# A change to a kernel

A Trainium2 kernel in raw Bass. Each change is traced through the code before it is run; then its result is given, and at the end why.

## The inputs

From the reference program:

~~~python
kernel_name = 'mk_vit_tower_postln_d1_tok_img1024_r4_1ee1a2'
~~~

The reference program's inputs, by name, type and shape:

~~~text
x: float32 [64, 3, 96, 96]
L0_tok_W: float32 [256, 768]
L0_tok_b: float32 [256]
L0_tok_cls_token: float32 [1, 1, 256]
L0_tok_pos_enc: float32 [1, 37, 256]
L0_attn_W_in: float32 [1024, 256]
L0_attn_conv_w: float32 [512, 1, 4]
L0_attn_conv_b: float32 [512]
L0_attn_W_x: float32 [33, 512]
L0_attn_W_dt: float32 [512, 1]
L0_attn_b_dt: float32 [512]
L0_attn_A_log: float32 [512, 16]
L0_attn_D_param: float32 [512]
L0_attn_W_out: float32 [256, 512]
L0_ffn_gate_w: float32 [32, 256]
L0_ffn_expert_gate: float32 [32, 128, 256]
L0_ffn_expert_up: float32 [32, 128, 256]
L0_ffn_expert_down: float32 [32, 256, 128]
L0_ffn_shared_gate_w: float32 [128, 256]
L0_ffn_shared_up_w: float32 [128, 256]
L0_ffn_shared_down_w: float32 [256, 128]
~~~

## The kernel

This version passes the check below. Parts that the changes do not touch are left out, as marked.

~~~python
from contextlib import ExitStack
import concourse.bass as bass
from concourse import mybir
F32 = mybir.dt.float32
BF16 = mybir.dt.bfloat16
I32 = mybir.dt.int32
U32 = mybir.dt.uint32
ALU = mybir.AluOpType
ACT = mybir.ActivationFunctionType
AX = mybir.AxisListType
P = 128
IMAGES, CHANNELS, SIDE, PATCH = 64, 3, 96, 16
GRID = SIDE // PATCH
PATCHES = GRID * GRID
TOKENS = PATCHES + 1
ROWS_ALL = IMAGES * TOKENS
FEATS = CHANNELS * PATCH * PATCH
DM, DI, STATES, TAPS = 256, 512, 16, 4
EXPERTS, TOPK, GROUPS, TOPG, HID = 32, 8, 8, 4, 128
PER_GROUP = EXPERTS // GROUPS
TI = 6
TILES = -(-IMAGES // TI)
N = TI * TOKENS
HALF = N // 2
NP = TI * PATCHES
KF, KM, KI = FEATS // P, DM // P, DI // P
FIRST_IMAGES = IMAGES - (TILES - 1) * TI
ROWS = 2 * STATES
SPLIT = 3 * ROWS
SPLITS = 4
BLOCKS = (ROWS_ALL * TOPK + EXPERTS * (P - 1)) // P
ROW = DM + EXPERTS
EW = 3 * DM
ARENA = EXPERTS * EW
# ... lines 35 to 41 stand in the diff
SCATTERS = (0, 0, 1, 1, 1, 0, 1, 1, 2, 3, 2, 2, 1, 1, 0, 0)
SCATTERS_LAST = (0, 0, 2, 2, 1, 1, 1, 2, 2, 1, 2, 1, 1, 0, 0, 0)
MAGIC = float(2 ** 23)
AHEAD = XG - 3
AT_BASE, AT_ADD, AT_STATS, AT_SHIFT, AT_OUT, AT_SEND = -1, 5, 17, 23, 24, 28
LAST_ROWS = tuple((b, TOPK - 1 - j) for j in range(3) for b in range(2)) + tuple((b, k) for b in range(2) for k in (4, 3, 2, 1, 0))
LAST_HALF = 11
LOGITS = 2 * N
EPS = 1e-5
SMALL = 2.0 ** -11
def images(t):
    return FIRST_IMAGES if t == 0 else TI
def width(t):
    return TOKENS * images(t)
def half(t):
    return width(t) // 2
def row0(t):
    return 0 if t == 0 else FIRST_IMAGES * TOKENS + N * (t - 1)
def scatter_rows(t):
    return -(-half(t) // 16) * 16
def blocks_by(t):
    return ((row0(t) + width(t)) * TOPK + EXPERTS * (P - 1)) // P
def pieces_of(t):
    cut = half(t) // 16 * 16
    return (0, cut), (cut, half(t))
def token_rows(rows, t):
    return rows[row0(t):row0(t) + width(t), :].rearrange("(b p) d -> p b d", b=2)
def cut(buf, t, c=KI):
    return buf[:, 0:c * width(t)].rearrange("p (c n) -> p c n", c=c)
def build(nc, x, w_tok, b_tok, cls_tok, pos, w_in_x, w_in_z, conv_w, conv_b, w_x, w_dt, b_dt, a_log, d_par, w_out,
          gate_w, experts, shared, out, pool_rows, y_rows, bases):
    with ExitStack() as ctx:
# ... lines 74 to 77 left out
        def sem(name):
            return ctx.enter_context(nc.semaphore(name))
# ... lines 80 to 95 left out
        drive = [carve(KI * N) for _ in range(DRIVES)]
        state = [carve(KI * N) for _ in range(2)]
        read = [carve(KI * N) for _ in range(3)]
        b_row = [carve(N) for _ in range(B_ROWS)]
# ... lines 100 to 119 left out
        before = sb("before", [P, P])
# ... lines 121 to 133 left out
        delta, du = [delta_even, delta_odd], [du_even, du_odd]
# ... lines 135 to 205 left out
        BC = [ps("BC0"), ps("BC1")]
# ... lines 207 to 209 left out
        PX, PG, PH, PY = Y, BC, D, [F, K]
        def pair(bank, t):
            return bank[:, 0:2 * width(t)].rearrange("p (c n) -> p c n", c=2)
# ... lines 213 to 226 left out
        cleared = sem("cleared")
        posb_step = sem("posb_step")
        columns_done = sem("columns_done")
        aexp_done = sem("aexp_done")
        inw4_done = sem("inw4_done")
        mixer_setup = sem("mixer_setup")
        filled = sem("filled")
        tok_done = sem("tok_done")
        h0_done = sem("h0_done")
        conv_done = sem("conv_done")
        conv_tanh = sem("conv_tanh")
        x2_done = sem("x2_done")
        dt_done = sem("dt_done")
        rows_done = sem("rows_done")
        bc_split = sem("bc_split")
        dt_taken = sem("dt_taken")
        soft_exp = sem("soft_exp")
        small_done = sem("small_done")
        series_done = sem("series_done")
        product_done = sem("product_done")
        soft_ln = sem("soft_ln")
        soft_sum = sem("soft_sum")
        delta_done = sem("delta_done")
        du_done = sem("du_done")
        bc_done = sem("bc_done")
# ... lines 252 to 258 stand in the diff
        y_added = sem("y_added")
        z_done = sem("z_done")
        z_tanh = sem("z_tanh")
        z2_done = sem("z2_done")
        gated_done = sem("gated_done")
        mixed = sem("mixed")
        stats_done = sem("stats_done")
        mv_done = sem("mv_done")
        refine_step = sem("refine_step")
        rstd_done = sem("rstd_done")
        h1_done = sem("h1_done")
        h1t_done = sem("h1t_done")
        h1t_copied = sem("h1t_copied")
        logits_done = sem("logits_done")
        ex_taken = sem("ex_taken")
        ex_done = sem("ex_done")
        route_step = sem("route_step")
        route_gate = sem("route_gate")
        chosen_done = sem("chosen_done")
        winv_done = sem("winv_done")
        weights_done = sem("weights_done")
        shared_gu = sem("shared_gu")
        shared_tanh = sem("shared_tanh")
        shared_act = sem("shared_act")
        shared_hid = sem("shared_hid")
        shared_out = sem("shared_out")
# ... lines 285 to 312 left out
        hidt_done = sem("hidt_done")
        hidt_copied = sem("hidt_copied")
        down_done = sem("down_done")
        ys_done = sem("ys_done")
        written = [sem(f"written{q}") for q in range(YS)]
        base_in = [sem(f"base_in{q}") for q in range(TOT)]
        gathered = [sem(f"gathered{k}") for k in range(TOPK)]
        gathered_last = [sem(f"gathered_last{k}") for k in range(TOPK)]
        summed = sem("summed")
        ostats_done = sem("ostats_done")
        omv_done = sem("omv_done")
        oeps_done = sem("oeps_done")
        opow_done = sem("opow_done")
        oshift_done = sem("oshift_done")
        out_done = sem("out_done")
        out_sent = [sem(f"out_sent{q}") for q in range(TOT)]
        EMBED_LOADS = [(posb[:], pos), (tokb[:], b_tok), (clsb[:], cls_tok)]
        CONV_LOADS = [(inw_x, w_in_x), (convw, conv_w.broadcast_to([P, TAPS, DI])),
                      (bias, conv_b.broadcast_to([SPLIT, DI]))]
        MIXER_LOADS = [(inw_z[:], w_in_z), (alog[:], a_log), (xw_raw[:], w_x), (dpar[:], d_par), (dt_scale[:], w_dt),
                       (dt_bias[:], b_dt)]
        LATER_LOADS = [(outw[:], w_out), (gatew[:], gate_w), (sharedw[:], shared)]
        CLEARED = 10
        ROUTE = 12
        REFINE = 3
# ... lines 338 to 347 stand in the diff
            nc.gpsimd.tensor_scalar(var_eps[0:h], mv[0:h, :, 1], EPS, None, ALU.add).then_inc(step, 1)
            nc.gpsimd.tensor_scalar(shift[0:h], mv[0:h, :, 0], -1.0, None, ALU.mult).then_inc(step, 1)
            pool.wait_ge(step, done - 1)
            nc.gpsimd.tensor_tensor(rstd[0:h], var_eps[0:h], minus_half[0:h], ALU.pow).then_inc(step, 1)
            pool.wait_ge(step, done)
            nc.gpsimd.tensor_tensor(shift[0:h], shift[0:h], rstd[0:h], ALU.mult).then_inc(ready, 1)
        def rank_bank(t):
            return K if t < TILES - 1 else F
        def both(buf, h):
            return buf[0:h, None, :].broadcast_to([h, 2, EXPERTS])
        block = ctx.enter_context(nc.Block())
        @block.sync
        def _(sp):
            sp.dma_start(tokw, w_tok).then_inc(tokw_in, 16)
            sp.dma_start(cut_patches(patches, 0), x[0][:, :, 0:PATCHES * images(0)]).then_inc(patches_in, 16)
            for to, of in EMBED_LOADS:
                sp.dma_start(to, of).then_inc(embed_in, 16)
            for to, of in CONV_LOADS:
                sp.dma_start(to, of).then_inc(conv_in, 16)
            for to, of in MIXER_LOADS:
                sp.dma_start(to, of).then_inc(mixer_in, 16)
            for to, of in LATER_LOADS:
                sp.dma_start(to, of).then_inc(later_in, 16)
            def load_patches(n):
                sp.wait_ge(tok_done, KM * n)
# ... lines 373 to 381 left out
            for f in range(FILLS):
                lo, hi = f * whole, BLOCKS if f == FILLS - 1 else (f + 1) * whole
                sp.dma_start(pool_rows[lo * P:hi * P, :].rearrange("(b p) d -> p b d", p=P),
                             filler[:, None, :].broadcast_to([P, hi - lo, ROW])).then_inc(filled, 16)
# ... lines 386 to 391 left out
            sp.wait_ge(du_done, TILES)
# ... lines 393 to 437 left out
        def _(pool):
# ... lines 439 to 504 left out
                nc.gpsimd.tensor_tensor(slot1[0:h], slot1[0:h], chosen[0:h], ALU.mult).then_inc(slots_done, 1)
                assert done[0] == ALLOC * (t + 1)
                yield
            def close(t):
                done = [HOT * t]
                def in_turn(ins):
                    done[0] += 1
                    ins.then_inc(hot_step, 1)
                    pool.wait_ge(hot_step, done[0])
                end = ends[(t + 1) % 2]
                in_turn(nc.gpsimd.tensor_scalar(opened[:], fresh[:], 0.0, None, ALU.is_gt))
                in_turn(nc.gpsimd.tensor_tensor(opened[:], opened[:], off_diff[:], ALU.mult))
                in_turn(nc.gpsimd.tensor_tensor(old_off[:], old_off[:], opened[:], ALU.subtract))
                in_turn(nc.gpsimd.tensor_tensor(past[:], block_no[:], both(end, P), ALU.subtract))
                in_turn(nc.gpsimd.tensor_scalar(past[:], past[:], 0.0, None, ALU.is_ge))
                in_turn(nc.gpsimd.tensor_tensor(past_sum[:], past_sum[:], past[:], ALU.add))
            def rows_ready(t):
                if t == 0:
                    pool.wait_ge(filled, 16 * FILLS)
                pool.wait_ge(h1_done, t + 1)
                pool.wait_ge(weights_done, t + 1)
                pool.wait_ge(slot_ready, t + 1)
            def scatter(t, b, k, landed):
                q, r = t % 2, scatter_rows(t)
                nc.gpsimd.indirect_dma_start(
                    out=pool_rows, out_offset=bass.IndirectOffsetOnAxis(ap=slot_of[q][0:r, b, k:k + 1], axis=0),
# ... lines 531 to 543 stand in the diff
                pool.wait_ge(soft_sum, n + 1)
                nc.gpsimd.tensor_tensor(cut(small, n), cut(small, n), cut(series, n), ALU.mult).then_inc(product_done, 1)
            def refine_mixed(t):
                pool.wait_ge(mv_done, t + 1)
                if t > 0:
                    pool.wait_ge(h1_done, t)
                refine(pool, half(t), refine_step, REFINE * (t + 1), rstd_done)
            def pieces(i, s):
                t, n = i - 1, i + 1
                back, mix, front = i >= 1, 0 <= i < TILES, n < TILES
                first, second = ALLOCATE if front else ALLOCATE_LAST
                if back and mix and s == first:
                    allocating[0] = allocation(t)
                if back and mix and s in (first, second):
                    next(allocating[0])
                if i >= 2 and mix:
                    of = SCATTERS if front else SCATTERS_LAST
                    for at in range(sum(of[:s]), sum(of[:s + 1])):
                        if at == 0:
                            rows_ready(i - 2)
                        scatter(i - 2, at // TOPK, at % TOPK, scattered[i % 2])
                if back and front and s == 15:
                    close(t)
            allocating = [None]
            for i in range(-1, TILES):
                for s in range(STATES):
                    g = STATES * i + s
                    if i >= 1 and s == 5:
# ... lines 572 to 578 stand in the diff
            for at in range(2 * TOPK):
                if at == EARLY_SCATTERS:
                    pool.wait_ge(last_eps, 1)
                    nc.gpsimd.tensor_tensor(rstd[0:HALF], var_eps[0:HALF], minus_half[0:HALF], ALU.pow).then_inc(last_root, 1)
                scatter(TILES - 2, at // TOPK, at % TOPK, scattered[(TILES - 2) % 2])
            rows_ready(TILES - 1)
            for k in reversed(range(TOPK)):
                for b in range(2):
                    scatter(TILES - 1, b, k, scattered_last[k])
            def gather(t, k, b, landed):
                r = scatter_rows(t)
                nc.gpsimd.indirect_dma_start(
                    out=gat[0:r, k, b, :], out_offset=None, in_=y_rows[0:(blocks_by(t) - k) * P, :],
                    in_offset=bass.IndirectOffsetOnAxis(ap=slot_all[0:r, t, b, k:k + 1], axis=0)).then_inc(landed, 16)
            def root(n, h, b):
                pool.wait_ge(oeps_done, n + 1)
                nc.gpsimd.tensor_tensor(rstd[0:h, b], var_eps[0:h, b], minus_half[0:h, b], ALU.pow).then_inc(opow_done, 1)
            def blocks_written(t, k):
                n = blocks_by(t) - k
                for q in range(YS) if k == TOPK - 1 else [(n - 1) % YS]:
                    pool.wait_ge(written[q], 16 * ((n - 1 - q) // YS + 1))
            pool.wait_ge(all_slots, TILES)
            for t in range(TILES - 1):
                for j in range(TOPK):
                    k = TOPK - 1 - j
                    blocks_written(t, k)
                    if t > 0:
# ... lines 606 to 622 left out
        def _(pe):
# ... lines 624 to 634 left out
            def convolve(n, c, k):
# ... lines 636 to 641 left out
                w = width(n)
# ... lines 643 to 653 left out
            def project_dt(n):
# ... lines 655 to 657 left out
                w = width(n)
                for c in range(KI):
                    mm = nc.tensor.matmul(F[:, 0:w], dtw[:, c, :], cut(x2[n % 2], n)[:, c, :], start=(c == 0), stop=(c == KI - 1))
                mm.then_inc(dt_done, 1)
            def project_bc(n):
                if n > 1:
                    pe.wait_ge(base_done, n - 1)
                w = width(n)
                for c in range(KI):
                    mm = nc.tensor.matmul(K[0:SPLIT, N:N + w], xw[:, c].rearrange("p a b -> p (a b)"), cut(x2[n % 2], n)[:, c, :],
                                          start=(c == 0), stop=(c == KI - 1))
                mm.then_inc(rows_done, 1)
            def project_z(i, b):
                if b == 1:
                    pe.wait_ge(z2_done, 2 * i + 1)
                else:
                    if i > 0:
                        pe.wait_ge(rank_taken, i)
                    else:
                        pe.wait_ge(mixer_in, 16 * len(MIXER_LOADS))
                    if i + 1 < TILES:
                        pe.wait_ge(bc_split, SPLITS * (i + 1) + 2)
                w = width(i)
                for c in range(2):
                    for k in range(KM):
                        at = 2 * b + c
                        mm = nc.tensor.matmul(K[:, c * w:(c + 1) * w].rearrange("p (a t) -> p a t", t=TOKENS),
                                              inw_z[:, k, at * P:(at + 1) * P], h0[i % 3][:, k, 0:images(i), :],
                                              start=(k == 0), stop=(k == KM - 1))
                mm.then_inc(z_done, 1)
            def spread(g):
                if (g + 1) % STATES == 0 and g + 1 < STATES * TILES:
# ... lines 690 to 697 stand in the diff
                    if 0 <= state_ < STATES * TILES:
                        i, s = divmod(state_, STATES)
                        w = width(i)
                        mm = nc.tensor.matmul(BC[g % 2][:, j * N:j * N + w], sel[:, STATES * j + s, :], bc_rows[i % 2][:, 0:w],
                                              start=True, stop=True)
                mm.then_inc(bc_done, 1)
            def add_x(i):
                w = width(i)
                for c in range(KI):
                    mm = nc.tensor.matmul(Y[c // 2][:, (c % 2) * w:(c % 2 + 1) * w], diag_d[:, c, :], cut(x2[i % 2], i)[:, c, :],
                                          start=False, stop=False, skip_group_check=True)
                mm.then_inc(x_added, 1)
            def add_up(g):
                i, s = divmod(g, STATES)
                if s == 0 and i > 0:
                    pe.wait_ge(gated_done, 2 * i)
                pe.wait_ge(read_done, g + 1)
                w = 2 * width(i)
                for j in range(2):
                    mm = nc.tensor.matmul(Y[j][:, 0:w], ident[:], read[g % 3][:, j * w:(j + 1) * w], start=(s == 0),
                                          stop=(s == STATES - 1), skip_group_check=True)
                mm.then_inc(y_added, 1)
            def add_tokens(t):
                h, a = half(t), images(t) // 2
                pe.wait_ge(z2_done, 2 * t + 2)
# ... lines 723 to 727 left out
            def project_out(t, b):
# ... lines 729 to 734 left out
                for c in range(KI):
                    mm = nc.tensor.matmul(to, cut(gated, t)[:, c, b * h:(b + 1) * h], outw[:, c, :], start=False, stop=(c == KI - 1),
                                          skip_group_check=True)
                mm.then_inc(mixed, 1)
            def turn_h1(t):
                h, w = half(t), width(t)
# ... lines 741 to 746 left out
            def route(t):
                h = half(t)
                pe.wait_ge(h1t_copied, t + 1)
                for b in range(2):
                    for k in range(KM):
                        mm = nc.tensor.matmul(K[0:h, LOGITS + b * EXPERTS:LOGITS + (b + 1) * EXPERTS], cut(h1t, t, KM)[:, k, b * h:(b + 1) * h],
                                              gatew[:, k, :], start=(k == 0), stop=(k == KM - 1))
                mm.then_inc(logits_done, 1)
            def shared_gate_up(t):
                w = width(t)
                if t == TILES - 1:
                    pe.wait_ge(ex_done, t + 1)
                for g in range(2):
                    for k in range(KM):
                        mm = nc.tensor.matmul(K[:, g * w:(g + 1) * w], sharedw[:, k * DM + g * P:k * DM + (g + 1) * P],
                                              cut(h1t, t, KM)[:, k, :], start=(k == 0), stop=(k == KM - 1))
# ... lines 763 to 785 left out
            def pieces(i, s):
                t, n = i - 1, i + 1
                back, mix, front = i >= 1, 0 <= i < TILES, n < TILES
                if front and s == 0:
                    for k in range(KM):
                        convolve(n, 1, k)
                if i == TILES - 1 and s == 2:
                    add_x(i)
                if back and s == 0:
                    add_tokens(t)
                if back and s in (2, 3):
                    project_out(t, s - 2)
                if front and s in (4, 5):
                    convolve(n, 2, s - 4)
                if back and s == 6:
                    turn_h1(t)
                if back and s == 7:
                    route(t)
                    if mix:
                        shared_gate_up(t)
                if front and s in (7, 8):
                    convolve(n, 3, s - 7)
                if back and not mix and s == 8:
                    shared_gate_up(t)
                if back and mix and s == 9:
                    shared_down(t)
                if front and s == 10:
                    project_dt(n)
                if back and s == (10 if mix else 11):
                    rank_chosen(t)
                if front and s == 10:
                    project_bc(n)
                if mix and s in (12, 14):
                    project_z(i, (s - 12) // 2)
                if i + 2 < TILES:
                    if s in (11, 13):
                        project_patches(i + 2, (s - 11) // 2)
                    if s in (14, 15):
                        convolve(i + 2, 0, s - 14)
                if 0 <= i < TILES - 1 and s == 13:
                    add_x(i)
# ... lines 827 to 831 left out
            for i in range(-1, TILES + 1):
                for s in range(STATES):
# ... lines 834 to 836 left out
                    pieces(i, s)
# ... lines 838 to 889 left out
        def _(act):
            act.wait_ge(pick_step, 2)
            nc.scalar.activation(sel[:], pick[:, :, None].broadcast_to([SPLIT, ROWS, P]), ACT.Copy).then_inc(sel_done, 1)
# ... lines 893 to 896 left out
            def tanh_conv(n, b):
# ... lines 898 to 901 left out
                nc.scalar.activation(cut(half_tanh, n)[:, 2 * b:2 * b + 2, :], pair(F, n), ACT.Tanh, scale=0.5).then_inc(conv_tanh, 1)
            def tanh_gate(i, b):
# ... lines 904 to 906 left out
                nc.scalar.activation(cut(tanh_z, i)[:, 2 * b:2 * b + 2, :], pair(K, i), ACT.Tanh, scale=0.5).then_inc(z_tanh, 1)
            def take_dt(n, c):
                if c == 0:
                    act.wait_ge(dt_done, n + 1)
                    if n > 0:
                        act.wait_ge(du_done, n)
                nc.scalar.activation(cut(soft, n)[:, c, :], F[:, 0:width(n)], ACT.Abs, scale=dt_scale[:, c:c + 1], bias=dt_bias[:, c:c + 1])
                last = nc.scalar.activation(cut(delta[n % 2], n)[:, c, :], F[:, 0:width(n)], ACT.Relu, scale=dt_scale[:, c:c + 1],
                                            bias=dt_bias[:, c:c + 1])
                if c == KI - 1:
                    last.then_inc(dt_taken, 1)
            def split(n, part):
                w, at, rows = width(n), SPLITS * n, bc_rows[n % 2]
                if part == 0:
                    act.wait_ge(rows_done, n + 1)
                    if n > 1:
                        act.wait_ge(bc_done, STATES * (n - 1) + 1)
                    nc.scalar.activation(rows[:, 0:w], K[0:SPLIT, N:N + w], ACT.Copy).then_inc(bc_split, 1)
                    return
                act.wait_ge(bc_split, at + 2)
                nc.scalar.activation(mid[:, 0:w], rest[:, 0:w], ACT.Copy)
                nc.scalar.activation(rows[ROWS:2 * ROWS, 0:w], rest[ROWS:2 * ROWS, 0:w], ACT.Copy).then_inc(bc_split, 1)
            def softplus_exp(n):
                act.wait_ge(dt_taken, n + 1)
                nc.scalar.activation(cut(soft, n), cut(soft, n), ACT.Exp, scale=-1.0).then_inc(soft_exp, 1)
            def softplus_series(n):
                act.wait_ge(small_done, n + 1)
                nc.scalar.activation(cut(series, n), cut(small, n), ACT.Identity, scale=-0.5, bias=one_col[:]).then_inc(series_done, 1)
            def softplus_ln(n):
                act.wait_ge(soft_exp, n + 1)
                nc.scalar.activation(cut(half_tanh, n), cut(soft, n), ACT.Ln, bias=one_col[:]).then_inc(soft_ln, 1)
# ... lines 938 to 946 stand in the diff
                    act.wait_ge(scan_done, 2 * (g - 1) + b + 1)
                elif b == 0:
                    act.wait_ge(mixer_setup, 1)
                if s == 0 and b == 0:
                    act.wait_ge(delta_done, i + 1)
                w = width(i)
                for c in range(2):
                    last = nc.scalar.activation(
                        D[b][:, c * w:(c + 1) * w].rearrange("p (a t) -> p a t", t=TOKENS)[:, :, 1:TOKENS],
                        cut(delta[i % 2], i)[:, 2 * b + c, :].rearrange("p (a t) -> p a t", t=TOKENS)[:, :, 1:TOKENS],
                        ACT.Exp, scale=aneg[:, s, 2 * b + c:2 * b + c + 1])
                last.then_inc(decay_done, 1)
            def normalise(t):
                h, q = half(t), t % 2
                act.wait_ge(rstd_done, t + 1)
                if t >= 2:
                    act.wait_ge(scattered[q], scattered_by(t - 2))
                elif t == 0:
                    act.wait_ge(cleared, CLEARED)
                for b in range(2):
                    last = nc.scalar.activation(hrow[q][0:h, b, 0:DM], K[0:h, b * DM:(b + 1) * DM], ACT.Identity,
                                                scale=rstd[0:h, b:b + 1], bias=shift[0:h, b:b + 1])
                last.then_inc(h1_done, 1)
            def copy_h1t(t):
                act.wait_ge(h1t_done, t + 1)
                if t > 0:
                    act.wait_ge(shared_gu, t)
                nc.scalar.activation(cut(h1t, t, KM), pair(K, t), ACT.Copy).then_inc(h1t_copied, 1)
# ... lines 975 to 985 left out
            def shared_gate(t):
# ... lines 987 to 989 left out
                nc.scalar.activation(tanh_s[:, 0:width(t)], K[:, 0:width(t)], ACT.Tanh, scale=0.5).then_inc(shared_tanh, 1)
            def take_ranks(t):
# ... lines 992 to 997 left out
                nc.scalar.activation(rank[0:h], K[0:h, 0:2 * EXPERTS].rearrange("p (b e) -> p b e", b=2), ACT.Copy)
                nc.scalar.activation(count[:], K[:, 2 * EXPERTS:3 * EXPERTS], ACT.Copy).then_inc(rank_taken, 1)
            def slot_numbers(t):
# ... lines 1001 to 1004 left out
                elif t == 0:
                    act.wait_ge(ints_step, 9)
                nc.scalar.activation(slot_of[t % 2][0:h], slot8[0:h], ACT.Copy).then_inc(slot_ready, 1)
                nc.scalar.activation(slot_all[0:h, t], slot8[0:h], ACT.Copy).then_inc(all_slots, 1)
            def weights(t):
                h = half(t)
                act.wait_ge(winv_done, t + 1)
                for b in range(2):
                    last = nc.scalar.activation(hrow[t % 2][0:h, b, DM:ROW], wsel[0:h, b, :], ACT.Copy, scale=winv[0:h, b:b + 1])
                last.then_inc(weights_done, 1)
            def pieces(i, s):
                t, n = i - 1, i + 1
                back, mix, front = i >= 1, 0 <= i < TILES, n < TILES
                if i >= 2 and mix and s == 1:
                    slot_numbers(i - 2)
                if front and s == 1:
                    tanh_conv(n, 0)
                if back and s == 5:
                    normalise(t)
                if back and s == 6:
                    copy_h1t(t)
                if back and s == 7:
                    logit_exp(t)
                if back and s == (7 if mix else 9):
                    shared_gate(t)
                if front and s == 8:
                    tanh_conv(n, 1)
                if front and s == 10:
                    for c in range(KI):
                        if c == KI - 1 and mix:
                            copy_b(STATES * i + s + 3)
                        take_dt(n, c)
                if back and mix and s == 10:
                    take_ranks(t)
                if front and s == 10:
                    split(n, 0)
                if front and s == 11:
                    split(n, 1)
                    softplus_exp(n)
                if mix and s in (12, 14):
                    tanh_gate(i, (s - 12) // 2)
                if back and s == (13 if front else 11):
                    weights(t)
                if front and s == 12:
                    if mix:
                        copy_b(STATES * i + s + 3)
                    nc.scalar.preload_act_table_set("natural_log_exp_and_others")
                    softplus_ln(n)
                    softplus_series(n)
# ... lines 1054 to 1060 stand in the diff
                        if 0 <= g + 1 < STATES * TILES:
                            decays(g + 1, b)
                        if b == 0 and pooled_next and s not in B_FIRST:
                            copy_b(g + 2)
                    pieces(i, s)
            act.wait_ge(table_ready, 2)
            def column_at(b):
                return nc.values_load(at_column[0:1, b:b + 1], engines=[mybir.EngineType.Activation], min_val=0, max_val=EXPERTS - 1,
                                      skip_runtime_bounds_check_because="an expert's number, 0 to 31")
            def copy_x(b):
                act.wait_ge(xt_done, b + 1)
                nc.scalar.activation(xt[b % 2][:], PX[b % 2][:, 0:DM], ACT.Copy).then_inc(xt_copied, 1)
            def gate_tanh(b):
                act.wait_ge(gu_done, b + 1)
                nc.scalar.activation(tanh_g[b % 2][:], PG[b % 2][:, 0:HID], ACT.Tanh, scale=0.5).then_inc(g_tanh, 1)
            def weigh(b, column):
                act.wait_ge(down_done, b + 1)
                if b >= YS:
                    act.wait_ge(written[b % YS], 16 * (b // YS))
                nc.scalar.activation(ys[b % YS], PY[b % 2][:, 0:DM], ACT.Copy,
                                     scale=xg[b % XG][:, bass.ds(column + DM, 1)]).then_inc(ys_done, 1)
            def out_normalise(t, b):
                h = half(t)
                act.wait_ge(oshift_done, t + 1 + (b if t == TILES - 1 else 0))
                nc.scalar.activation(total[t % TOT][0:h, b], total[t % TOT][0:h, b], ACT.Identity, scale=rstd[0:h, b:b + 1],
# ... lines 1086 to 1101 left out
        def _(dve):
# ... lines 1103 to 1112 left out
            for q in range(3):
                for m in range(KM):
                    nc.vector.tensor_copy(h0[q][:, m, :, 0:1], posb[:, m:m + 1, 0:1].broadcast_to([P, TI, 1]))
            def tokens(n):
# ... lines 1117 to 1120 left out
                for m in range(KM):
                    last = nc.vector.tensor_tensor(
                        h0[n % 3][:, m, 0:images(n), 1:TOKENS],
                        F[:, m * np_:(m + 1) * np_].rearrange("p (a t) -> p a t", t=PATCHES),
                        posb[:, m:m + 1, 1:TOKENS].broadcast_to([P, images(n), PATCHES]), ALU.add)
# ... lines 1126 to 1142 left out
            def set_up_mixer():
# ... lines 1144 to 1146 left out
                nc.vector.tensor_scalar(dtw, xw_raw[:, :, 0:1].broadcast_to([P, KI, P]), 0.5, None, ALU.mult)
# ... lines 1148 to 1153 left out
            def silu_conv(n, b):
# ... lines 1155 to 1157 left out
                nc.vector.scalar_tensor_tensor(cut(x2[n % 2], n)[:, 2 * b:2 * b + 2, :], cut(half_tanh, n)[:, 2 * b:2 * b + 2, :], 1.0,
                                               pair(F, n), ALU.add, ALU.mult).then_inc(x2_done, 1)
            def split(n, part):
                w, at = width(n), SPLITS * n
                rows, bank = bc_rows[n % 2], K[:, N:2 * N]
                if part == 0:
                    dve.wait_ge(bc_split, at + 1)
                    nc.vector.tensor_tensor(rest[:, 0:w], bank[0:SPLIT, 0:w], rows[:, 0:w], ALU.subtract).then_inc(bc_split, 1)
                    return
                dve.wait_ge(bc_split, at + 3)
                nc.vector.tensor_tensor(rows[2 * ROWS:SPLIT, 0:w], rest[2 * ROWS:SPLIT, 0:w], mid[2 * ROWS:SPLIT, 0:w],
                                        ALU.subtract).then_inc(bc_split, 1)
            def softplus_small(n):
                dve.wait_ge(soft_exp, n + 1)
                nc.vector.tensor_scalar(cut(small, n), cut(soft, n), SMALL, None, ALU.min).then_inc(small_done, 1)
            def softplus_large(n):
                dve.wait_ge(small_done, n + 1)
                dve.wait_ge(soft_ln, n + 1)
                nc.vector.scalar_tensor_tensor(cut(soft, n), cut(half_tanh, n), ln_small[:], cut(delta[n % 2], n), ALU.max,
                                               ALU.add).then_inc(soft_sum, 1)
            def softplus_sum(n):
                dve.wait_ge(soft_sum, n + 1)
                dve.wait_ge(product_done, n + 1)
                nc.vector.scalar_tensor_tensor(cut(delta[n % 2], n), cut(soft, n), ln_small[:], cut(small, n), ALU.subtract,
                                               ALU.add).then_inc(delta_done, 1)
            def delta_x(n):
# ... lines 1184 to 1206 stand in the diff
                i, s = divmod(g, STATES)
# ... lines 1208 to 1215 stand in the diff
                                        BC[g % 2][:, None, N:N + width(i)].broadcast_to([P, KI, width(i)]),
                                        ALU.mult).then_inc(read_done, 1)
            def silu_z(i, b):
                dve.wait_ge(z_tanh, 2 * i + b + 1)
                nc.vector.scalar_tensor_tensor(cut(z2, i)[:, 2 * b:2 * b + 2, :], cut(tanh_z, i)[:, 2 * b:2 * b + 2, :], 1.0,
                                               pair(K, i), ALU.add, ALU.mult).then_inc(z2_done, 1)
            def gate(t):
                dve.wait_ge(z2_done, 2 * t + 2)
                dve.wait_ge(y_added, STATES * (t + 1))
                if t > 0:
                    dve.wait_ge(mixed, 2 * t)
                for b in range(2):
                    nc.vector.scalar_tensor_tensor(cut(gated, t)[:, 2 * b:2 * b + 2, :], pair(Y[b], t), 0.5,
                                                   cut(z2, t)[:, 2 * b:2 * b + 2, :], ALU.mult, ALU.mult).then_inc(gated_done, 1)
            def moments(t):
                h = half(t)
                dve.wait_ge(mixed, 2 * t + 2)
                if t > 0:
                    dve.wait_ge(rstd_done, t)
                for b in range(2):
                    nc.vector.bn_stats(stats[0:h, b, :], K[0:h, b * DM:(b + 1) * DM]).then_inc(stats_done, 1)
                for b in range(2):
                    dve.wait_ge(stats_done, 2 * t + b + 1)
                    last = nc.vector.bn_aggr(mv[0:h, b, :], stats[0:h, b, :])
                last.then_inc(mv_done, 1)
# ... lines 1241 to 1247 left out
            def shared_expert(t):
                w = width(t)
# ... lines 1250 to 1264 left out
            def router(t):
# ... lines 1266 to 1289 left out
                in_turn(nc.vector.tensor_tensor(
                    masked[0:h].rearrange("p b (g e) -> p b g e", g=GROUPS), score[0:h].rearrange("p b (g e) -> p b g e", g=GROUPS),
                    gmask[0:h, :, :, None].broadcast_to([h, 2, GROUPS, PER_GROUP]), ALU.mult))
# ... lines 1293 to 1341 left out
            def add_blocks(t, g):
                dve.wait_ge(alloc_step, ALLOC * t + 5)
                dve.wait_ge(decay_done, 2 * g + 1)
                nc.vector.tensor_tensor_scan(ends[(t + 1) % 2][:], D[0][:, 0:1].broadcast_to([P, EXPERTS]), fresh[:],
# ... lines 1346 to 1363 left out
            def pieces(i, s):
                t, n = i - 1, i + 1
                back, mix, front = i >= 1, 0 <= i < TILES, n < TILES
                if back and s == 0:
                    gate(t)
                if i >= 2 and mix and s == 0:
                    slots(i - 2)
                if i == TILES - 1 and s == 15:
                    slots(i - 1)
                if front and s == 2:
                    silu_conv(n, 0)
                if back and s == 4:
                    moments(t)
                if front and s == 9:
                    silu_conv(n, 1)
                if back and mix and s == 8:
                    shared_expert(t)
                if back and s in (8, 9, 10):
                    if s == 8:
                        routing[0] = router(t)
                    next(routing[0])
                if i == TILES and s == 1:
                    prepare_last(t - 1)
                if i == TILES and s == 5:
                    last_shift(t)
                if back and mix and s == 9:
                    residual(t)
                if front and s == 11:
                    split(n, 0)
                if mix and s in (13, 15):
                    silu_z(i, (s - 13) // 2)
                if front and s == 13:
                    softplus_large(n)
                if i + 2 < TILES and s == 13 and mix:
                    tokens(i + 2)
                if front and s == 14:
                    softplus_sum(n)
                    delta_x(n)
                    if not mix:
                        tokens(n + 1)
                if i == TILES and s == 11:
                    allocate_last(t)
                    slots(t)
                    close_last(t)
            routing = [None]
            set_up_conv(0)
            tokens(0)
            set_up_conv(1)
            set_up_bias()
            set_up_mixer()
            for i in range(-1, TILES + 1):
                for s in range(STATES):
                    g = STATES * i + s
                    if 0 <= i < TILES:
                        if i >= 1 and s == (14 if i + 1 < TILES else 13):
                            add_blocks(i - 1, g)
                        scan(g, 0)
                        scan(g, 1)
                    if i + 1 < TILES and s == 12:
# ... lines 1423 to 1430 stand in the diff
            for j in range(2):
                nc.vector.scalar_tensor_tensor(past[:, j], past_sum[:, j], 1.0, past_weight[:, j], ALU.mult, ALU.mult,
                                               accum_out=block_expert[:, j:j + 1]).then_inc(expert_done, 1)
            shared_expert(TILES - 1)
            dve.wait_ge(table_done, 1)
            nc.vector.tensor_scalar(at_weight[:], F[0:1, 0:2 * P], float(EW), None, ALU.mult).then_inc(table_ready, 1)
            nc.vector.tensor_copy(at_column[:], F[0:1, 0:2 * P]).then_inc(table_ready, 1)
            residual(TILES - 1)
            def hidden(b):
                dve.wait_ge(g_tanh, b + 1)
                nc.vector.scalar_tensor_tensor(act_g[b % 2][:], tanh_g[b % 2][:], 1.0, PG[b % 2][:, 0:HID], ALU.add,
                                               ALU.mult).then_inc(g_act, 1)
                dve.wait_ge(g_act, b + 1)
                nc.vector.scalar_tensor_tensor(hid[b % 2][:], act_g[b % 2][:], 0.5, PG[b % 2][:, HID:2 * HID], ALU.mult,
                                               ALU.mult).then_inc(hid_done, 1)
            def copy_hid(b):
                dve.wait_ge(hidt_done, b + 1)
                nc.vector.tensor_copy(hidt[b % 2][:], PH[b % 2][:, 0:HID]).then_inc(hidt_copied, 1)
            def add_rows(t, k):
                h = half(t)
                if k == TOPK - 1:
                    dve.wait_ge(base_in[t % TOT], 32 * (t // TOT + 1))
                else:
                    dve.wait_ge(summed, TOPK * t + TOPK - 1 - k)
                dve.wait_ge(gathered[k], 32 * (t + 1))
# ... lines 1456 to 1564 left out
~~~

## The check

Each version is built for the chip and then run in the instruction-level simulator with its race detector on. The run must end, and the outputs must be finite and agree with the reference within bounds. A version can fail by a data race, a semaphore race, a deadlock, NaN or inf, wrong values, a read of memory that it has not written, or a refusal by the build. The simulator fills memory that was never written with NaN and refuses most reads of bytes that still belong to an earlier tile.

## Change 1, to the kernel above

~~~diff
--- before.py
+++ after.py
@@ -35,7 +35,6 @@
 EARLY_EXPERTS = 20
 XG, YS, TOT = 8, 6, 3
 DRIVES, B_ROWS = 4, 4
-OWN = (0,)
 ALLOCATE, ALLOCATE_LAST = (12, 14), (11, 13)
 EARLY_SCATTERS = 6
 B_FIRST = (1, 8, 9, 10, 11, 12, 13, 14)
@@ -252,7 +251,6 @@
         b_copied = sem("b_copied")
         decay_done = sem("decay_done")
         drive_done = sem("drive_done")
-        own_drive = sem("own_drive")
         scan_done = sem("scan_done")
         read_done = sem("read_done")
         x_added = sem("x_added")
@@ -338,10 +336,6 @@
         ALLOC = 16
         HOT = 6
         FILLS = 6
-        def by_pool(g):
-            return g % STATES not in OWN
-        def pooled(g):
-            return sum(by_pool(n) for n in range(g))
         def scattered_by(t):
             return 16 * 16 * (t // 2 + 1)
         def refine(pool, h, step, done, ready):
@@ -531,13 +525,13 @@
                     in_=hrow[q][0:r, b, :], in_offset=None).then_inc(landed, 16)
             def drives(g):
                 i = g // STATES
-                pool.wait_ge(b_copied, pooled(g + 1))
-                if g % STATES == 1:
+                pool.wait_ge(b_copied, g + 1)
+                if g % STATES == 0:
                     pool.wait_ge(du_done, i + 1)
                 if g >= DRIVES:
                     pool.wait_ge(scan_done, 2 * (g - DRIVES + 1))
                 nc.gpsimd.tensor_tensor(cut(drive[g % DRIVES], i), cut(du[i % 2], i),
-                                        b_row[pooled(g) % B_ROWS][:, None, 0:width(i)].broadcast_to([P, KI, width(i)]), ALU.mult
+                                        b_row[g % B_ROWS][:, None, 0:width(i)].broadcast_to([P, KI, width(i)]), ALU.mult
                                         ).then_inc(drive_done, 1)
             def multiply_series(n):
                 pool.wait_ge(series_done, n + 1)
@@ -572,7 +566,7 @@
                         refine_mixed(i - 1)
                     if i + 1 < TILES and s == 14:
                         multiply_series(i + 1)
-                    if 0 <= g + 2 < STATES * TILES and by_pool(g + 2):
+                    if 0 <= g + 2 < STATES * TILES:
                         drives(g + 2)
                     pieces(i, s)
             rows_ready(TILES - 2)
@@ -690,8 +684,6 @@
                     pe.wait_ge(bc_split, SPLITS * ((g + 1) // STATES + 1))
                     if g < 0:
                         pe.wait_ge(sel_done, 1)
-                if g == 1:
-                    pe.wait_ge(own_drive, 1)
                 if g >= 2:
                     pe.wait_ge(read_done, g - 1)
                 for j, state_ in ((0, g + 1), (1, g)):
@@ -938,9 +930,9 @@
             def copy_b(g):
                 w = width(g // STATES)
                 act.wait_ge(bc_done, g + 1)
-                if pooled(g) >= B_ROWS:
-                    act.wait_ge(drive_done, pooled(g) - B_ROWS + 1)
-                nc.scalar.activation(b_row[pooled(g) % B_ROWS][:, 0:w], BC[(g - 1) % 2][:, 0:w], ACT.Copy).then_inc(b_copied, 1)
+                if g >= B_ROWS:
+                    act.wait_ge(drive_done, g - B_ROWS + 1)
+                nc.scalar.activation(b_row[g % B_ROWS][:, 0:w], BC[(g - 1) % 2][:, 0:w], ACT.Copy).then_inc(b_copied, 1)
             def decays(g, b):
                 i, s = divmod(g, STATES)
                 if g >= 1:
@@ -1054,7 +1046,7 @@
             for i in range(-1, TILES + 1):
                 for s in range(STATES):
                     g = STATES * i + s
-                    pooled_next = 0 <= g + 2 < STATES * TILES and by_pool(g + 2)
+                    pooled_next = 0 <= g + 2 < STATES * TILES
                     if pooled_next and s in B_FIRST and not (s in (11, 13) and i + 1 < TILES):
                         copy_b(g + 2)
                     for b in range(2):
@@ -1184,23 +1176,12 @@
                 dve.wait_ge(delta_done, n + 1)
                 nc.vector.scalar_tensor_tensor(cut(du[n % 2], n), cut(x2[n % 2], n), 0.5, cut(delta[n % 2], n), ALU.mult,
                                                ALU.mult).then_inc(du_done, 1)
-            def drives(g):
-                i = g // STATES
-                dve.wait_ge(bc_done, g + 1)
-                if g % STATES == 0:
-                    dve.wait_ge(du_done, i + 1)
-                nc.vector.tensor_tensor(cut(drive[g % DRIVES], i), cut(du[i % 2], i),
-                                        BC[(g - 1) % 2][:, None, 0:width(i)].broadcast_to([P, KI, width(i)]), ALU.mult
-                                        ).then_inc(own_drive, 1)
             def scan(g, b):
                 i, s = divmod(g, STATES)
                 lo, hi = 2 * b * width(i), 2 * (b + 1) * width(i)
                 dve.wait_ge(decay_done, 2 * g + b + 1)
                 if b == 0:
-                    if by_pool(g):
-                        dve.wait_ge(drive_done, pooled(g + 1))
-                    else:
-                        dve.wait_ge(own_drive, g + 1 - pooled(g + 1))
+                    dve.wait_ge(drive_done, g + 1)
                 nc.vector.tensor_tensor_scan(state[g % 2][:, lo:hi], D[b][:, 0:hi - lo], drive[g % DRIVES][:, lo:hi], 0.0, ALU.mult,
                                              ALU.add).then_inc(scan_done, 1)
             def reads(g):
@@ -1208,8 +1189,8 @@
                 dve.wait_ge(scan_done, 2 * g + 2)
                 if g + 1 == STATES * TILES:
                     dve.wait_ge(bc_done, g + 2)
-                elif by_pool(g + 1):
-                    dve.wait_ge(b_copied, pooled(g + 2))
+                else:
+                    dve.wait_ge(b_copied, g + 2)
                 if g >= 3 and s < 4:
                     dve.wait_ge(y_added, g - 2)
                 nc.vector.tensor_tensor(cut(read[g % 3], i), cut(state[g % 2], i),
@@ -1423,8 +1404,6 @@
                         split(i + 1, 1)
                     if i + 1 < TILES and s == 13:
                         softplus_small(i + 1)
-                    if 0 <= g + 1 < STATES * TILES and not by_pool(g + 1):
-                        drives(g + 1)
                     if 0 <= i < TILES:
                         reads(g)
                     pieces(i, s)
~~~

### Trace

1. The hunks in order.
 - Constants: `OWN` goes.
 - Semaphores: `own_drive` goes.
 - Helpers: `by_pool` and `pooled` go.
 - Pool `drives`: `b_copied` count becomes `g + 1`, the `du_done` wait moves from state 1 to state 0 of a tile, and the `b_row` slot becomes `g % B_ROWS`.
 - Pool loop: `drives(g + 2)` runs for every state.
 - PE `spread`: `if g == 1: pe.wait_ge(own_drive, 1)` goes.
 - ACT `copy_b`: counts and slot use plain `g`; it still reads `BC[(g - 1) % 2]`.
 - ACT loop: `pooled_next` is true for every valid state.
 - DVE: its own `drives` goes; `scan` waits `drive_done, g + 1`; `reads` waits `b_copied, g + 2`; the loop call goes.

2. Counts of `b_copied`. ACT must call `copy_b` once per state, in order.
 - At i=-1, s=14: g=-2, so g+2=0. 14 is in `B_FIRST` and is not 11 or 13, so `copy_b(0)` is issued before the decays. This is new.
 - At i=-1, s=15: `copy_b(1)` after b=0.
 - In a middle tile, s=10 issues `copy_b(16i+12)` in the loop and `copy_b(16i+13)` in `pieces`. s=11 is excluded, s=12 issues 14 and then 15, s=13 is excluded, s=14 issues `copy_b(16(i+1))`, and s=15 issues the next.
 - In the last tile s=14 and s=15 are out of range.
 Every state is copied exactly once and in order, so `g + 1` is the right count.

3. Slots of `b_row`. `copy_b(4)` reuses slot 0 and waits `drive_done >= 1`, which is `drives(0)`. `copy_b(16)` reuses slot 0 and waits 13, which is `drives(12)`. `drives(g)` reads slot `g % 4` after `b_copied >= g+1`. The `drive` slots are covered as well: `drives(4)` waits `scan_done >= 2`, both halves of scan 0. Names and shapes are unchanged, and GpSimd touches only SBUF here.

4. Does the earlier `du_done` wait close a cycle? Pool at s=14 runs `multiply_series(i+1)` and then `drives(16(i+1))`, which waits `du_done >= i+2`.
 - DVE makes that in `pieces` at s=14, by `softplus_sum` and `delta_x`. It needs `product_done`, which Pool issues just before.
 - DVE first needs scan 16i+14, whose drive Pool issued at s=12, and `reads(16i+14)`, which needs `copy_b(16i+15)`, issued by ACT at s=12.
 - `small_done` comes from DVE at s=13 before `reads`. ACT waits for it at s=12, after decays 13 are issued, so scan 13 does not hang.
 No cycle appears here.

5. `add_blocks` on DVE at s=14 waits `alloc_step, ALLOC * t + 5`, before the scan. Pool's allocation runs its first part at s=12 and its second at s=14 after `drives(g + 2)`. If step 5 lay in the second part, Pool would wait on `du_done` while DVE waited on Pool. The lines of `allocation` that split the 16 steps are left out. The placement, first part at 12 and DVE's addition at 14, fits a count of 5 within the first part. No printed line shows a hang.

6. ACT at s=14 now blocks in `copy_b(16(i+1))` before decays 16i+15. It waits `bc_done >= 16(i+1)+1`, which is `spread(16i+15)`. That spread waits `bc_split >= 4(i+2)`, complete after DVE's s=12 part, and `read_done >= 16i+14`, which is `reads(16i+13)`. Both precede DVE's s=14 work, so ACT proceeds.

7. The banks BC in steady state. `spread(g)` writes `BC[g % 2]`: columns from 0 hold B of state g+1, columns from N hold C of state g. Its readers are `copy_b(g+1)` on ACT and `reads(g)` on DVE.
 - The next writer of the bank is `spread(g+2)`, which waits `read_done >= g+1`, so `reads(g)` is done.
 - `reads(g)` itself waits `b_copied >= g+2`, so `copy_b(g+1)` is done.
 For example `spread(2)` waits `read_done >= 1`; `reads(0)` waits `b_copied >= 2`; `copy_b(1)` on BC[0] is finished. At a tile edge `spread(17)` waits `read_done >= 16`, `reads(15)` waits `b_copied >= 17`, and `copy_b(16)` is finished. The chain closes.

8. Does the chain also cover its first link, g=-1? `spread(-1)` writes BC[1] (`-1 % 2` is 1) with B of state 0 only; there is no `reads(-1)`. Its reader is now `copy_b(0)`, `BC[(0 - 1) % 2][:, 0:w]`, also BC[1]. The next writer is `spread(1)`: j=0 puts B of state 2 into columns 0:w of BC[1], j=1 puts C of state 1 from N.
 - Waits in `spread(1)`: `(1 + 1) % 16` is not 0; `g >= 2` is false; the removed `own_drive` wait stood precisely here. No wait is left in the function.
 - Before the change, the reader of that bank was DVE's drive for state 0, and `own_drive >= 1` ordered it. The reader has moved to ACT, and no `b_copied` wait replaces it.

9. Could something earlier on PE imply `b_copied >= 1`? The PE queue between `spread(-1)` and `spread(1)` holds pieces of tile -1 at s=14 and s=15, `convolve(1, 0, k)`. Its wait lines are left out; its input is `h0` of tile 1, made by DVE's `tokens(1)` after `delta_x(0)` at s=14. The printed waits of that DVE chain are `soft_sum`, `product_done` and `delta_done`. They descend from ACT's s=12 softplus work, which precedes `copy_b(0)` on ACT and says nothing about its completion. `add_up(0)` needs `read_done >= 1`, and `reads(0)` does imply `copy_b(0)`. But `copy_b(2)`, issued at ACT's g=0, needs `spread(1)`, and an add-up of state 0 belongs after `spread(1)` in the pipeline. The loop lines that place these calls are left out; no printed wait orders the pair.

10. Consequence of step 8: a PE write and an ACT read of the same columns of BC[1] are unordered. The Trainium skill's PSUM page says that two engines in one bank and quadrant at once raise a collision, and that such accesses should be guarded by semaphores. In time, `copy_b(0)` may well run first, but a race detector looks for the ordering, not the luck.

11. Weighing. Counts, slots, bank reuse from `spread(2)` on and the tile-edge waits all hold. The possible allocation cycle depends on unseen lines and looks unlikely. The uncovered link is `spread(1)` against `copy_b(0)`, met right at the start of the first tile. The forecast is a data race on BC1; wrong values would follow only if the write actually overtook the copy.

Verdict before the run: it fails with a data race (chance of passing: 10 in 100).

### Result

The version failed with a data race.

~~~text
PsumBankConflict: PSUM bank conflict (core 0): PE WRITE(BC1) and the earlier Activation READ(BC1) both use PSUM bank 3, partitions 0-31, and nothing orders them: the earlier instruction is Activation instruction #20 and engine PE is only synchronized with Activation instructions through #19.
Prior Instruction I-10819 : ACT Activation wait:S[bc_done]>=1 out=[dt.float32@arena_set+23688:[[24576, 128], [1, 148]]] in=[dt.float32@BC1_set:[[512, 128], [1, 148]], 0, 1, 0] func=ActivationFunctionType.Copy  update:S[b_copied]++1
Current Instruction I-3346 :  PE Matmult out=[dt.float32@BC1_set:[[512, 128], [1, 148]]] in=[dt.bfloat16@bc_rows0_set:[[222, 96], [1, 148]], dt.bfloat16@sel_set+256:[[4096, 96], [1, 128]]] start_tensor_calc=True stop_tensor_calc=True tile_size=(128, 128) tile_position=(0, 0) 
~~~

## Trying a fix

Step 8 found this fault. The PE Matmult is `spread(1)` overwriting BC1; the Activation read of BC1, waiting `bc_done` >= 1, is `copy_b(0)`, Activation instruction #20, while PE is synchronized only through #19. The repair must supply `b_copied` >= 1 before that matmul.

~~~diff
--- before.py
+++ after.py
@@ -685,4 +685,6 @@
                     if g < 0:
                         pe.wait_ge(sel_done, 1)
+                if g == 1:
+                    pe.wait_ge(b_copied, 1)
                 if g >= 2:
                     pe.wait_ge(read_done, g - 1)
~~~

The first `b_copied` increment belongs to `copy_b(0)`, so the wait orders its read before `spread(1)`. That copy needs only `spread(-1)`, so no cycle is expected. Later increments come from the same ACT queue, after the counted one. From `spread(2)` on, `read_done` covers the copies through `reads`. The remaining risk is the allocation order at tile ends, which rests on left-out lines; a pass is likely. Chance of passing: 88 in 100.

The patched version passed the check.

The run confirms that one `b_copied` wait orders the first reuse of BC1, and that neither a deadlock nor a second fault lay behind it; the patched version was not run on a chip. The patch cures the fault and keeps the whole change; at that one point PE again waits for the bank's reader. The forecast's doubt about the allocation order rested on left-out lines. No other printed place needs mending.

## Why change 1 failed

The deciding rule, that two engines may not touch one PSUM bank and quadrant unordered, comes from the message. The Trainium skill's PSUM page agrees: an overlap raises `PSUM_COLLISION` and mostly gives the reader wrong data. Before the change `pe.wait_ge(own_drive, 1)` covered DVE's read of that bank. A chip would be harmed whenever the two overlap, and also if the write came first, because `copy_b(0)` would then take B of state 2; how often either would happen was not measured.

The trace in hindsight. The forecast was right, and step 8 decided it.

The counts of steps 3, 6 and 7 recheck: `copy_b(16)` waits `drive_done` 13, `spread(17)` waits `read_done` 16, and `spread(16i+15)` brings `bc_done` to 16(i+1)+1.

Step 9 rested on left-out lines, namely the waits in `convolve` and the placement of the PE calls. The failing run settles it, because the check found no order between the pair.

Step 5 guessed how `allocation` is split. The patched version keeps that order on Pool, with `drives(g + 2)` before `pieces(i, s)` at s = 14, and it ran to the end. The patch only adds a wait, so it cannot have removed a cycle: the one that step 5 considered is not in the failing version either.

To carry over. When a PSUM bank's reader moves to another engine and a one-time wait is removed, check the first reuse of the bank separately, because the steady-state wait may be skipped there by a guard such as `g >= 2`.
